# A change to a kernel

A Trainium2 kernel in Tile for eight cores. Each change is traced through the code before it is run; then its result is given, and at the end why.

## The inputs

From the reference program:

~~~python
kernel_name = 'mk_xattn_seq_d2_seqx_r8_ac713a'
~~~

The reference program's inputs, by name, type and shape, before any split over the cores:

~~~text
x: bfloat16 [128, 64, 128]
ctx_512: bfloat16 [128, 64, 64]
fside_BxSxS_0: bfloat16 [128, 64, 64]
L0_xattn_a_ln1_g: bfloat16 [128]
L0_xattn_a_ln1_b: bfloat16 [128]
L0_xattn_a_ln2_g: bfloat16 [64]
L0_xattn_a_ln2_b: bfloat16 [64]
L0_xattn_a_Wq: bfloat16 [128, 128]
L0_xattn_a_bq: bfloat16 [128]
L0_xattn_a_Wk: bfloat16 [64, 128]
L0_xattn_a_bk: bfloat16 [128]
L0_xattn_a_Wv: bfloat16 [64, 128]
L0_xattn_a_bv: bfloat16 [128]
L0_xattn_a_Wo: bfloat16 [128, 128]
L0_xattn_a_bo: bfloat16 [128]
L0_xattn_v_ln1_g: bfloat16 [128]
L0_xattn_v_ln1_b: bfloat16 [128]
L0_xattn_v_ln2_g: bfloat16 [64]
L0_xattn_v_ln2_b: bfloat16 [64]
L0_xattn_v_Wq: bfloat16 [128, 128]
L0_xattn_v_bq: bfloat16 [128]
L0_xattn_v_Wk: bfloat16 [64, 128]
L0_xattn_v_bk: bfloat16 [128]
L0_xattn_v_Wv: bfloat16 [64, 128]
L0_xattn_v_bv: bfloat16 [128]
L0_xattn_v_Wo: bfloat16 [128, 128]
L0_xattn_v_bo: bfloat16 [128]
L0_xattn_ln_g: bfloat16 [128]
L0_xattn_ln_b: bfloat16 [128]
L0_xattn_fc_W: bfloat16 [128, 128]
L0_xattn_fc_b: bfloat16 [128]
L1_xattn_Wq: bfloat16 [128, 128]
L1_xattn_bq: bfloat16 [128]
L1_xattn_Wk: bfloat16 [64, 128]
L1_xattn_bk: bfloat16 [128]
L1_xattn_Wv: bfloat16 [64, 128]
L1_xattn_bv: bfloat16 [128]
L1_xattn_Wo: bfloat16 [128, 128]
L1_xattn_bo: bfloat16 [128]
~~~

## The kernel

This version passes the check below. Parts that the changes do not touch are left out, as marked.

~~~python
from concourse import mybir
from concourse.libnrt import PhysicalAddress, get_dma_mask_from_physical, logical_to_physical_core_id
BF = mybir.dt.bfloat16
F32 = mybir.dt.float32
AF = mybir.ActivationFunctionType
OP = mybir.AluOpType
AX = mybir.AxisListType
ET = mybir.EngineType
G = 2
EPS = 1e-5
SCALE = 128.0 ** -0.5
LOOK = 60
WARM_AT = 5000
FILL_RATE = 1.9
# ... lines 15 to 26 stand in the diff
def input_shard_spec():
    a = ("core_a", "core_b", "hbm")
    return {"x": (a, None, None), "ctx_512": (a, None, None), "fside_BxSxS_0": (a, None, None)}
def kernel(tc, ins, outs):
    nc = tc.nc
    pe, act, dve, pool, sp = nc.tensor, nc.scalar, nc.vector, nc.gpsimd, nc.sync
    L0 = lambda n: ins["L0_xattn_" + n]
    L1 = lambda n: ins["L1_xattn_" + n]
# ... lines 35 to 42 left out
    ):
        cnt = [0]
        def S(shape, dt=BF, name=None):
            cnt[0] += 1
            return sb.tile(shape, dt, name="%s_%d" % (name or "t", cnt[0]))
        def PS(dt=F32):
            cnt[0] += 1
            return ps.tile([128, 512 if dt == F32 else 1024], dt, name="ps%d" % cnt[0], tag="rot")
        xs = [S([128, 4, 128], name="x") for _ in range(G)]
        cf = [S([128, 8, 64], name="cf") for _ in range(G)]
        c1 = [S([128, 4, 64], name="c1") for _ in range(G)]
        wq = [S([128, 128], name="wq") for _ in range(2)]
# ... lines 55 to 61 stand in the diff
            V[n] = S([128, 1], name=n)
        for n in ("boa", "fcb", "q1"):
            V[n] = S([128, 1], F32, name=n)
        V["bq"], V["bv"] = S([128, 2], name="bq"), S([128, 2], name="bv")
        xv = ins["x"][:, :, :].rearrange("b s d -> (b s) d")
        def load_x(e, g):
            e.dma_start(out=xs[g][:], in_=xv[512 * g:512 * g + 512, :].rearrange("(p t) d -> p t d", t=4))
        def load_a(e, g):
            e.dma_start(out=cf[g][0:64], in_=ins["ctx_512"][8 * g:8 * g + 8, :, :].rearrange("b k c -> k b c"))
# ... lines 71 to 77 stand in the diff
        pool.memset(ident[:], 0.0)
        pool.affine_select(out=ident[:], in_=ident[:], compare_op=OP.not_equal, fill=1.0, base=0,
                           pattern=[[-1, 128]], channel_multiplier=1)
        b2d = S([128, 2], name="b2d")
        dve.memset(b2d[:], 0.0)
        load_x(sp, 0)
        load_a(act, 0)
        load_v(sp, 0)
        ld(act, wk[0:64], L0("a_Wk")[:, :])
        ld(sp, wk[64:128], L0("v_Wk")[:, :])
        ld(pool, g2f[0:64], col(L0("a_ln2_g")))
        ld(pool, g2f[64:128], col(L0("v_ln2_g")))
        ld(sp, wq[0][:], L0("a_Wq")[:, :])
        ld(sp, wq[1][:], L0("v_Wq")[:, :])
# ... lines 92 to 94 left out
        ld(pool, V["b1v"][:], col(L0("v_ln1_b")))
        ld(pool, V["bq"][:, 0:1], col(L0("a_bq")))
        ld(pool, V["bq"][:, 1:2], col(L0("v_bq")))
        load_x(sp, 1)
        load_a(sp, 1)
        load_v(sp, 1)
        ld(sp, wv[0:64], L0("a_Wv")[:, :])
        ld(sp, wv[64:128], L0("v_Wv")[:, :])
        ld(sp, wo[0][:], L0("a_Wo")[:, :])
        ld(sp, wo[1][:], L0("v_Wo")[:, :])
        ld(pool, b2d[0:64, 0:1], col(L0("a_ln2_b")))
        ld(pool, b2d[64:128, 1:2], col(L0("v_ln2_b")))
        ld(pool, V["bv"][:, 0:1], col(L0("a_bv")))
        ld(pool, V["bv"][:, 1:2], col(L0("v_bv")))
# ... lines 109 to 121 stand in the diff
        ld(pool, V["v1"][:], col(L1("bv")))
        ld(pool, V["o1"][:], col(L1("bo")))
        eps = S([128, 1], F32, name="eps")
        dve.memset(eps[:], EPS)
        ones = S([128, 128], name="onesbd")
        dve.memset(ones[:], 0.0)
        dve.memset(ones[0:64, 0:64], 1.0)
        dve.memset(ones[64:128, 64:128], 1.0)
        cen = S([128, 128], name="cen")
        dve.scalar_tensor_tensor(cen[:], ones[:], -1.0 / 64, ident[:], op0=OP.mult, op1=OP.add)
        one = S([128, 128], name="one")
# ... lines 133 to 161 stand in the diff
            if alloc:
                wr.append(alloc)
                psum_tiles[alloc] = n
            if free:
                rd.append(free)
            def dep(m, war):
                if m is not n:
                    n.deps[m] = n.deps.get(m, True) and war
            for key in rd:
                for m in last_w.get(key, []):
                    dep(m, False)
                if key in psum_tiles:
                    for m in readers.get(key, []):
                        dep(m, False)
            for key in wr:
                for m in readers.get(key, []):
                    dep(m, True)
                for m in last_w.get(key, []):
                    dep(m, True)
            for key in rd:
                readers.setdefault(key, []).append(n)
            for key in wr:
                last_w[key] = [n]
                readers[key] = []
            nodes.append(n)
            return n
# ... lines 188 to 194 stand in the diff
            for n in nodes:
                for m in n.deps:
                    m.succ.append(n)
# ... lines 198 to 203 stand in the diff
            left = [n for n in nodes if n.eng != "dma"]
            done = set(n for n in nodes if n.eng == "dma")
            for n in done:
                n.end = n.at
            order, work = [], []
            while left:
                best = {}
                for n in left:
                    if any(m not in done for m in n.deps):
                        continue
                    if n.alloc and not slots[n.buf]:
                        continue
# ... lines 216 to 221 stand in the diff
                    _, t, eng = min(cand)
                    best.setdefault(eng, []).append((t, n))
                assert best, "no slot order"
                pick = None
                for eng, c in best.items():
                    t0 = min(t for t, _ in c)
                    t, n = max(((t, n) for t, n in c if t <= t0 + LOOK), key=lambda e: e[1].rank)
                    if pick is None or t < pick[0]:
                        pick = (t, n, eng)
                t, n, n.eng = pick
                n.start, n.end = t, t + dur_at(n, n.eng, t)
# ... lines 233 to 242 stand in the diff
                    slots[n.buf].remove(m)
                    holder[n.alloc] = n.buf
                if n.free:
                    slots[holder[n.free]].append(n.end + LAT[n.eng])
                done.add(n)
# ... lines 248 to 250 left out
        PT = {}
        scrap = pwarm.tile([128, 512], F32, name="scrap")
        def warm(n):
            mm(scrap[:, 0:n].rearrange("p (a b) -> p a b", b=128), ones[:], ones[:].unsqueeze(1).to_broadcast([128, n // 128, 128]))
        def run(order):
            for n in order:
                if n.alloc:
                    cnt[0] += 1
                    if n.buf == "rot":
                        PT[n.alloc] = ps.tile([128, 512], F32, name="ps%d" % cnt[0], tag="rot")
                    elif n.buf == "rotb":
                        PT[n.alloc] = ps.tile([128, 1024], BF, name="ps%d" % cnt[0], tag="rot")
                    else:
                        PT[n.alloc] = po.tile([128, 512], F32, name="o%d" % cnt[0])
                cols = n.fill
                while cols >= 128:
                    warm(min(cols // 128 * 128, 512))
                    cols -= 512
                n.opts[n.eng][1]()
        def arrive(key, at):
            n = N("dma", 0, None, w=key, at=at)
        ACTP = lambda n, ptr=0: 51 + n * 0.833 + 93 * ptr
        ACTS = lambda n, ptr=0: 93 + n * 0.833 + 93 * ptr
        DVE1 = lambda n: 66 + n * 1.04
        HS = [slice(0, 64), slice(64, 128)]
        bl = lambda t_, h: t_[:].rearrange("d (t h j pp) -> d h j t pp", t=4, h=2, j=4)[:, h]
        f2 = lambda ap: ap.rearrange("p a b -> p (a b)")
# ... lines 278 to 283 stand in the diff
        for key, at in ARRIVE.items():
            arrive(key, at)
        def rstd(key, st, m, n):
            r, q = S([128, m], F32), S([128, m], F32)
            if m <= 4:
# ... lines 289 to 291 left out
                N("act", 190, lambda: act.activation(q[:], mv[:, :, 1], AF.Ln, bias=eps[:, 0:1]),
                  r=" ".join(key + "v%d" % i for i in range(m)), w=key + "l")
            else:
                d, v = S([128, m], F32), S([128, m], F32)
                sk = " ".join(key + "st%d" % i for i in range(m))
                N("dve", 75, lambda: dve.tensor_tensor(d[:], st[:, :, 1], st[:, :, 4], op=OP.subtract), r=sk, w=key + "d")
                N("dve", 75, lambda: dve.tensor_tensor(v[:], st[:, :, 2], st[:, :, 5], op=OP.add), r=sk, w=key + "q")
                N("dve", 75, lambda: dve.scalar_tensor_tensor(d[:], d[:], n / 4.0, d[:], op0=OP.mult, op1=OP.mult),
                  r=key + "d", w=key + "d")
                N("dve", 75, lambda: dve.tensor_tensor(v[:], v[:], d[:], op=OP.add), r=key + "d", w=key + "q")
                N("act", 190, lambda: act.activation(q[:], v[:], AF.Ln, bias=eps[:, 0:1], scale=1.0 / n), r=key + "q", w=key + "l")
            N("act", 100, lambda: act.activation(r[:], q[:], AF.Exp, scale=-0.5), r=key + "l", w=key + "r")
            return r
        def scaled_T(key, src, srckey, r, out, out_eng):
            dg = S([128, 4, 128], name="dg")
            for t in range(4):
                SC(dg[:, t, :], ident[:], r[:, t:t + 1], key + "r ident", key + "dg%d" % t)
            for t in range(4):
                N("pe", 107, lambda t=t: mm(PT[key + "pt"][:, 128 * t:128 * t + 128], src[:, t, :], dg[:, t, :]),
# ... lines 311 to 317 stand in the diff
            st = S([128, 4, 6], F32)
            for t in range(4):
                N("dve", 202, lambda t=t: dve.bn_stats(st[:, t, :], xs[g][:, t, :]), r="X%d" % g, w=X + "st%d" % t)
            r = rstd(X, st, 4, 128)
            scaled_T(X, xs[g], "X%d" % g, r, B[g]["xT"], "act")
        def stage_xt(g):
            def f():
                for t in range(4):
                    tr(PT["xt%d" % g][:].bitcast(BF)[:, 128 * t:128 * t + 128], xs[g][:, t, :])
            N("pe", 430, f, r="X%d ident" % g, alloc="xt%d" % g)
            EV(B[g]["xt"][:], lambda: PT["xt%d" % g][:].bitcast(BF)[:, 0:512], 512, "xraw%d" % g, "xt%d" % g, True)
        def stage_c(g):
            C = "c%d" % g
            st = S([128, 8, 6], F32)
            for b in range(8):
                N("dve", 135, lambda b=b: dve.bn_stats(st[:, b, :], cf[g][:, b, :]), r="CA%d CV%d" % (g, g),
                  w=C + "st%d" % b)
# ... lines 335 to 359 stand in the diff
            for i in range(2):
                SC(wqg[:, i, :], wq[i][:], g1f[:, i:i + 1], "wq%s g1%d" % (("0", "1_")[i], i), "wqg%d" % i)
            for i in range(2):
                N("pe", 107, lambda i=i: mm(PT["pq"][:, 128 * i:128 * i + 128], wqg[:, i, :], cen1[:]), r="wqg%d ident" % i,
                  w="pq" if i else "", alloc=None if i else "pq")
            EV(f2(wqT[:]), lambda: PT["pq"][:, 0:256], 256, "wqT", "pq")
            def f():
                for i in range(2):
                    mm(PT["pm"][:, 64 * i:64 * i + 64], wqT[:, i, :], wkc[:, 64 * i:64 * i + 64])
            N("pe", 107, f, r="wqT wkc", alloc="pm")
            EV(W["mav"][:], lambda: PT["pm"][:, 0:128], 128, "mav", "pm")
            def f():
# ... lines 372 to 379 stand in the diff
            W["c0"], W["dc0"] = S([128, 1], F32), S([128, 128])
            W["vo"], W["voT"] = vv[:, 0:128], vv[:, 128:256]
            SC(wvg[:], wv[:], g2f[:, 0:1], "wva wvv g2", "wvg")
            N("pe", 107, lambda: mm(PT["pk2"][:, 0:128], wvg[:], cen[:]), r="wvg ident", alloc="pk2")
            EV(wvc[:], lambda: PT["pk2"][:, 0:128], 128, "wvc", "pk2")
            def f():
                for i in range(2):
# ... lines 387 to 393 stand in the diff
            def f():
                for i in range(2):
                    mm(PT["pc0"][:, 0:1], wo[i][:], vb[:, i:i + 1], start=i == 0, stop=i == 1)
            N("pe", 60, f, r="vb wo0 wo1_", alloc="pc0")
            N("dve", 130, lambda: dve.scalar_tensor_tensor(W["c0"][:], PT["pc0"][:, 0:1], V["boa"][:, 0:1], V["bov"][:], op0=OP.add,
                                                           op1=OP.add), r="boa bov", w="c0", free="pc0")
            SC(W["dc0"][:], ident[:], W["c0"][:, 0:1], "c0 ident", "dc0")
# ... lines 401 to 407 stand in the diff
                mm(PT["pw"][:, 0:128], cen1[:], wg[:])
                mm(PT["pw"][:, 128:256], wg[:], cen1[:])
            N("pe", 215, f, r="wg ident", alloc="pw")
            EV(wpp[:], lambda: PT["pw"][:, 0:256], 256, "wp", "pw")
# ... lines 412 to 426 stand in the diff
                mm(PT["pm2"][:, 64:128], W["voT"], W["m1"])
            N("pe", 107, f, r="wp vo m1", alloc="pm2")
            EV(W["wm1"][:], lambda: PT["pm2"][:, 0:128], 128, "wm1", "pm2")
            def f():
                mm(PT["pc1"][:, 0:1], fcw[:], V["lnb"][:])
                mm(PT["pc1"][:, 1:2], fcw[:], V["lnb"][:], start=True, stop=False)
                mm(PT["pc1"][:, 1:2], wo1[:], V["v1"][:], start=False, stop=True)
            N("pe", 90, f, r="fcw lnb wo1 v1", alloc="pc1")
            N("dve", 130, lambda: dve.scalar_tensor_tensor(ycol[:], PT["pc1"][:, 0:1], V["fcb"][:, 0:1], W["c0"][:], op0=OP.add,
                                                           op1=OP.add), r="pc1 fcb c0", w="ycol")
            N("dve", 130, lambda: dve.scalar_tensor_tensor(cfc[:], PT["pc1"][:, 1:2], V["fcb"][:, 0:1], V["o1"][:], op0=OP.add,
# ... lines 438 to 509 stand in the diff
            N("pe", 430, f, r="X%d ident" % g, alloc=K("O"), buf="o")
            N("pe", 430, lambda: mm(PT[K("O")][:].rearrange("p (t d) -> p t d", t=4), one[:],
                                    W["dc0"][:].unsqueeze(1).to_broadcast([128, 4, 128]), start=False, stop=False, skip=True),
              r="dc0", w=K("O"))
            st = S([128, 4, 6], F32)
            o = "o%d" % g
            for t in range(4):
                N("pe", 107, lambda t=t: mm(PT[K("O")][:, 128 * t:128 * t + 128], cT[:, 128 * t:128 * t + 128], W["vo"], start=False,
                                            stop=True, skip=True),
                  r=K("ctxT0") + " " + K("ctxT1") + " vo " + K("O"), w=K("O%d" % t))
            for t in range(4):
                N("dve", 198, lambda t=t: dve.bn_stats(st[:, t, :], PT[K("O")][:, 128 * t:128 * t + 128]), r=K("O%d" % t),
                  w=o + "st%d" % t)
            sk = " ".join(o + "st%d " % t + K("O%d" % t) for t in range(4))
            N("act", ACTP(512), lambda: act.copy(b["ob"][:].rearrange("p t d -> p (t d)"), PT[K("O")][:]), r=sk, w=K("ob"))
            r = rstd(o, st, 4, 128)
            scaled_T(o, b["ob"], K("ob"), r, b["oT"], "act")
        def stage_1(g):
            K0 = lambda n: "%s_%d" % (n, g)
            b = B[g]
# ... lines 530 to 612 stand in the diff
            stage_x(g)
            stage_c(g)
        prep_1()
        prep_2()
        prep_3()
        for g in range(G):
            stage_xt(g)
            stage_cT(g)
            stage_0(g)
# ... lines 622 to 634 stand in the diff
                    inc = 0
# ... lines 636 to 642 stand in the diff
~~~

## The check

Each version is built for the chip and then run in the instruction-level simulator with its race detector on. The run must end, and the outputs must be finite and agree with the reference within bounds. A version can fail by a data race, a semaphore race, a deadlock, NaN or inf, wrong values, a read of memory that it has not written, or a refusal by the build. The simulator fills memory that was never written with NaN and refuses most reads of bytes that still belong to an earlier tile. Tile gives a tile its slot at its first write; tiles of one tag take their slots in the order in which the code first writes them, while other ready work may be reordered; a deadlock over slots is found when the kernel is built.

## Change 1, to the kernel above

~~~diff
--- before.py
+++ after.py
@@ -15,12 +15,12 @@
 FILL_TO = 4300
 BONUS = [2500, 0]
 _HW = [("X0", 1), ("CA0", 2), ("CV0", 2), ("wka", 2), ("wkv", 2), ("wq0", 1), ("wq1_", 1), ("X1", 1), ("CA1", 2), ("CV1", 2), ("wva", 2),
-       ("wvv", 2), ("wo0", 1), ("wo1_", 1), ("wq1", 1), ("wk1", 2), ("fcw", 1), ("wv1", 2), ("wo1", 1), ("CB0", 2), ("CB1", 2)]
+       ("wvv", 2), ("wo0", 1), ("wo1_", 1), ("wq1", 1), ("wk1", 2), ("fcw", 1), ("wv1", 2), ("wo1", 1), ("CB0", 3), ("CB1", 3)]
 _SW = ["g2a", "g2", "g10", "g11", "b1a", "b1v", "bqa", "bqv", "b2a", "b2v", "bva", "bvv", "boa", "bov", "lng", "lnb", "fcb", "q1", "v1", "o1"]
 ARRIVE = {"ident": 1300, "ones": 700}
 _t = 50
 for _k, _n in _HW:
-    _t += 380 if _n == 1 else 550
+    _t += (0, 380, 550, 800)[_n]
     ARRIVE[_k] = _t + 2000
 for _i, _k in enumerate(_SW):
     ARRIVE[_k] = 3300 + 535 * _i
@@ -55,7 +55,7 @@
         wo = [S([128, 128], name="wo") for _ in range(2)]
         wk, wv = S([128, 128], name="wk"), S([128, 128], name="wv")
         fcw, wq1, wo1 = S([128, 128], name="fcw"), S([128, 128], name="wq1"), S([128, 128], name="wo1")
-        wk1, wv1 = S([64, 128], name="wk1"), S([64, 128], name="wv1")
+        wkv1 = S([128, 128], name="wkv1")
         V = {}
         g2f, g1f, lngf = S([128, 1], F32, name="g2f"), S([128, 2], F32, name="g1f"), S([128, 1], F32, name="lngf")
         for n in ("b1a", "b1v", "bov", "lnb", "v1", "o1"):
@@ -71,7 +71,9 @@
         def load_v(e, g):
             e.dma_start(out=cf[g][64:128], in_=ins["fside_BxSxS_0"][8 * g:8 * g + 8, :, :].rearrange("b k c -> k b c"))
         def load_c1(e, g):
-            e.dma_start(out=c1[g][64:128], in_=ins["ctx_512"][8 * g + 4:8 * g + 8, :, :].rearrange("b k c -> k b c"))
+            src = ins["ctx_512"][8 * g:8 * g + 8, :, :].rearrange("(s h j) k c -> h k s j c", s=2, h=2)[1]
+            for s in range(2):
+                e.dma_start(out=c1[g][64:128, 2 * s:2 * s + 2], in_=src[:, s])
         def ld(e, dst, src):
             e.dma_start(out=dst, in_=src)
         ident = S([128, 128], name="ident")
@@ -109,13 +111,13 @@
         ld(pool, V["boa"][:], col(L0("a_bo")))
         ld(pool, V["bov"][:], col(L0("v_bo")))
         ld(sp, wq1[:], L1("Wq")[:, :])
-        ld(sp, wk1[:], L1("Wk")[:, :])
+        ld(sp, wkv1[0:64], L1("Wk")[:, :])
         ld(sp, fcw[:], L0("fc_W")[:, :])
         ld(pool, lngf[:], col(L0("ln_g")))
         ld(pool, V["lnb"][:], col(L0("ln_b")))
         ld(pool, V["fcb"][:], col(L0("fc_b")))
         ld(pool, V["q1"][:], col(L1("bq")))
-        ld(sp, wv1[:], L1("Wv")[:, :])
+        ld(sp, wkv1[64:128], L1("Wv")[:, :])
         ld(sp, wo1[:], L1("Wo")[:, :])
         load_c1(sp, 0)
         load_c1(sp, 1)
@@ -133,29 +135,29 @@
         dve.memset(one[:], 1.0)
         cen1 = S([128, 128], name="cen1")
         dve.tensor_scalar(cen1[:], ident[:], -1.0 / 128, None, op0=OP.add)
-        sel = S([8, 8, 64], name="sel")
-        dve.tensor_copy(sel[:], ident[0:8, 0:8].unsqueeze(2).to_broadcast([8, 8, 64]))
         def mm(out, lhsT, rhs, start=True, stop=True, skip=False):
             pe.matmul(out, lhsT=lhsT, rhs=rhs, start=start, stop=stop, skip_group_check=skip)
         def tr(out, in_):
             k = in_.shape[0]
             pe.transpose(out, in_, ident[0:k, 0:k])
-        ov = outs[0][:, :, :].rearrange("b s d -> (b s) d").rearrange("(r g p s t) d -> g s p r (t d)", r=8, g=2, p=128, s=2)
-        mine = [S([128, 256], name="mine") for _ in range(2 * G)]
-        every = [S([128, 8, 256], name="every") for _ in range(2 * G)]
+        ov = outs[0][:, :, :].rearrange("b s d -> (b s) d").rearrange("(r g s p t) d -> g s p r (t d)", r=8, g=2, p=64, s=2)
+        PIECES = [(0, 0, 0, 512), (0, 1, 0, 512), (1, 0, 0, 512), (1, 1, 0, 256), (1, 1, 256, 256)]
+        mine = [S([128, n], name="mine") for _, _, _, n in PIECES]
+        every = [S([128, 8, n], name="every") for _, _, _, n in PIECES]
         pid = sp.partition_id()
         nodes, last_w, readers, psum_tiles = [], {}, {}, {}
         LAT = {"pe": 200, "act": 143, "dve": 130, "pool": 150, "dma": 0}
         class Node:
             pass
         SAME = {"pe": 0, "dve": 127, "act": 143, "pool": 60, "dma": 0}
-        def N(eng, dur, fn, r="", w="", alloc=None, free=None, bonus=0, at=0, buf="rot", alt=None, cols=None):
+        def N(eng, dur, fn, r="", w="", alloc=None, free=None, bonus=0, at=0, buf="rot", alt=None, cols=None, mode="A"):
             n = Node()
             n.opts = {eng: (dur, fn)}
             if alt:
                 n.opts[alt[0]] = alt[1:]
             n.eng = eng if len(n.opts) == 1 else None
             n.cols = dur if cols is None else cols
+            n.mode = mode
             n.alloc, n.free, n.buf, n.bonus, n.at = alloc, free, buf, bonus, at
             n.deps = {}
             rd, wr = r.split(), w.split()
@@ -188,7 +190,8 @@
         def wait(m, n_eng, war):
             return (0 if war else SAME[n_eng]) if m.eng == n_eng else LAT[m.eng]
         def dur_at(n, eng, t):
-            return n.opts[eng][0] * (0.62 if eng == "pe" and t > WARM_AT else 1)
+            d = n.opts[eng][0]
+            return d * (0.62 if t > WARM_AT else 1) + 109 * (n.mode[0] != n.mode[-1]) if eng == "pe" else d
         def schedule():
             for n in nodes:
                 n.succ = []
@@ -198,6 +201,7 @@
             for n in reversed(nodes):
                 eng, (dur, _) = min(n.opts.items(), key=lambda e: e[1][0])
                 n.rank = n.bonus + dur + max([(0 if eng == "pe" and "pe" in m.opts else LAT[eng]) + m.rank for m in n.succ], default=0)
+            last = "A"
             free = {"pe": 0, "act": 1400, "dve": 1400, "pool": 0}
             slots = {"rot": [0] * 5, "o": [0, 0]}
             holder = {}
@@ -216,6 +220,8 @@
                     cand = []
                     for eng in n.opts:
                         t = max([free[eng]] + [m.end + wait(m, eng, war) for m, war in n.deps.items()])
+                        if eng == "pe" and n.mode[0] != last:
+                            t = max(t, free[eng] + 109)
                         if n.alloc:
                             t = max(t, min(slots[n.buf]))
                         cand.append((t + dur_at(n, eng, t), t, eng))
@@ -233,10 +239,11 @@
                 n.fill = 0
                 if n.eng == "pe":
                     if t > WARM_AT:
-                        gap = int((t - free["pe"] - 60) * FILL_RATE)
+                        gap = int((t - free["pe"] - 60 - 109 * ((last != "A") + (n.mode[0] != "A"))) * FILL_RATE)
                         need = FILL_TO - sum(c for at, c in work if at > t - 3413)
                         n.fill = max(0, min(gap, need))
                     work.append((t, n.fill + n.cols))
+                    last = n.mode[-1]
                 free[n.eng] = n.end
                 if n.alloc:
                     m = min(slots[n.buf])
@@ -278,6 +285,9 @@
         def EV(out, src, n, w, free, half=False):
             N("act", ACTP(n), lambda: act.copy(out, src()), w=w, free=free,
               alt=("dve", 66 + n * (0.52 if half else 1.04), lambda: dve.tensor_copy(out, src())))
+        def EVB(out, src, n, bias, r, w, free):
+            N("act", ACTP(n, 1), lambda: act.activation(out, src(), AF.Identity, bias=bias), r=r, w=w, free=free,
+              alt=("dve", 125 + n * 1.04, lambda: dve.tensor_scalar(out, src(), bias, None, op0=OP.add)))
         def SC(out, src, scale, r, w):
             N("dve", 163, lambda: dve.tensor_scalar(out, src, scale, None, op0=OP.mult), r=r, w=w,
               alt=("act", 293, lambda: act.activation(out, src, AF.Copy, scale=scale)))
@@ -311,7 +321,7 @@
                   r=srckey + " " + key + "dg%d" % t, w=key + "pt" if t else "", alloc=None if t else key + "pt")
             EV(out[:], lambda: PT[key + "pt"][:], 512, key + "T", key + "pt")
         B = [{k: S(sh, name=k) for k, sh in dict(
-            xT=[128, 512], oT=[128, 512], xt=[128, 512], ch=[128, 4, 2, 64], chT=[128, 4, 128], cT=[128, 4, 64],
+            xT=[128, 512], oT=[128, 512], xt=[128, 512], ch=[128, 8, 64], chT=[128, 8, 64], cT=[128, 4, 64],
             ctxT=[128, 512], ob=[128, 4, 128]).items()} for _ in range(G)]
         def stage_x(g):
             X = "x%d" % g
@@ -335,25 +345,25 @@
             r = rstd(C, st, 8, 64)
             ch = B[g]["ch"]
             N("dve", 602, lambda: dve.tensor_tensor(
-                ch[:].rearrange("p j h c -> p h j c"), cf[g][:].rearrange("p (h j) c -> p h j c", h=2),
-                r[:].rearrange("p (h j) -> p h j", h=2).unsqueeze(3).to_broadcast([128, 2, 4, 64]), op=OP.mult),
+                ch[:], cf[g][:], r[:].unsqueeze(2).to_broadcast([128, 8, 64]), op=OP.mult),
               r=C + "r CA%d CV%d" % (g, g), w="ch%d" % g)
             def f():
-                for j in range(4):
-                    tr(PT[C + "p"][:].bitcast(BF)[:, 128 * j:128 * j + 128], ch[:, j, :, :].rearrange("p h c -> p (h c)"))
-            N("pe", 430, f, r="ch%d ident" % g, alloc=C + "p")
+                for j in range(8):
+                    for i in range(2):
+                        pe.transpose(PT[C + "p"][:].bitcast(BF)[HS[i], 64 * j:64 * j + 64], ch[HS[i], j, :], ident[HS[i], HS[i]])
+            N("pe", 430, f, r="ch%d ident" % g, alloc=C + "p", cols=215, mode="B")
             EV(f2(B[g]["chT"][:]), lambda: PT[C + "p"][:].bitcast(BF)[:, 0:512], 512, "chT%d" % g, C + "p", True)
         def stage_cT(g):
             C = "cr%d" % g
             def f():
                 for j in range(4):
                     for h in range(2):
-                        tr(PT[C][:].bitcast(BF)[HS[h], 64 * j:64 * j + 64], cf[g][0:64, 4 * h + j, :])
-            N("pe", 330, f, r="CA%d ident" % g, alloc=C)
+                        tr(PT[C][:].bitcast(BF)[HS[h], 64 * j:64 * j + 64], cf[g][0:64, j // 2 * 4 + 2 * h + j % 2, :])
+            N("pe", 215, f, r="CA%d ident" % g, alloc=C, cols=107, mode="B")
             EV(f2(B[g]["cT"][:]), lambda: PT[C][:].bitcast(BF)[:, 0:256], 256, "cT%d" % g, C, True)
         def prep_1():
             wkg, wkc, wqg, wqT = S([128, 128]), S([128, 128]), S([128, 2, 128]), S([128, 2, 128])
-            W["mav"], W["qb"], W["wkc"] = S([128, 128]), S([128, 2]), wkc
+            W["mav"], W["pb"], qb = S([128, 128]), S([128, 1], F32), S([128, 2])
             SC(wkg[:], wk[:], g2f[:, 0:1], "wka wkv g2", "wkg")
             N("pe", 107, lambda: mm(PT["pk"][:, 0:128], wkg[:], cen[:]), r="wkg ident", alloc="pk")
             EV(wkc[:], lambda: PT["pk"][:, 0:128], 128, "wkc", "pk")
@@ -372,8 +382,13 @@
                 for i, n in enumerate("av"):
                     mm(PT["pqb"][:, i:i + 1], wq[i][:], V["b1" + n][:])
             N("pe", 60, f, r="wq0 wq1_ b1a b1v", alloc="pqb")
-            N("dve", 69, lambda: dve.tensor_tensor(W["qb"][:], PT["pqb"][:, 0:2], V["bq"][:], op=OP.add), r="bqa bqv", w="qb",
-              free="pqb")
+            N("dve", 69, lambda: dve.tensor_tensor(qb[:], PT["pqb"][:, 0:2], V["bq"][:], op=OP.add), r="pqb bqa bqv", w="qb")
+            def f():
+                for i in range(2):
+                    mm(PT["pqb"][HS[i], 4:5], wkc[:, HS[i]], qb[:, i:i + 1])
+            N("pe", 60, f, r="qb wkc", w="pqb", mode="C", cols=2)
+            N("dve", 68, lambda: dve.tensor_copy(W["pb"][:], PT["pqb"][:, 4:5]), w="pb", free="pqb",
+              alt=("act", 52, lambda: act.copy(W["pb"][:], PT["pqb"][:, 4:5])))
         def prep_2():
             wvg, wvc, vv = S([128, 128]), S([128, 128]), S([128, 256])
             vb = S([128, 2])
@@ -387,7 +402,7 @@
                     mm(PT["pv"][:, 128 + 64 * i:192 + 64 * i], wo[i][:], wvc[:, 64 * i:64 * i + 64])
                 for i in range(2):
                     mm(PT["pv"][64 * i:64 * i + 64, 0:128], wvc[:, 64 * i:64 * i + 64], wo[i][:])
-            N("pe", 330, f, r="wvc wo0 wo1_", alloc="pv")
+            N("pe", 215, f, r="wvc wo0 wo1_", alloc="pv", mode="AC")
             EV(vv[:], lambda: PT["pv"][:, 0:256], 256, "vo", "pv")
             N("pe", 60, lambda: mm(PT["pvb"][:, 0:2], wv[:], b2d[:]), r="wva wvv b2a b2v", alloc="pvb")
             N("dve", 69, lambda: dve.tensor_tensor(vb[:], PT["pvb"][:, 0:2], V["bv"][:], op=OP.add), r="bva bvv", w="vb", free="pvb")
@@ -401,7 +416,7 @@
         def prep_3():
             wg, wpp, wT, mvo = S([128, 128]), S([128, 256]), S([128, 256]), S([128, 192])
             ycol, cfc, qb1 = S([128, 1]), S([128, 1], F32), S([128, 1])
-            W["wm1"], W["dc1"], W["qb1"], W["wk1T"] = S([128, 128]), S([128, 128]), qb1, wT[:, 128:192]
+            W["wm1"], W["dc1"], W["pb1"] = S([128, 128]), S([128, 128]), S([128, 1], F32)
             W["wp"], W["m1"], W["vo1"] = wpp[:, 0:128], mvo[:, 0:64], mvo[:, 64:192]
             SC(wg[:], fcw[:], lngf[:, 0:1], "fcw lng", "wg")
             def f():
@@ -412,15 +427,13 @@
             def f():
                 p = PT["pt1"][:].bitcast(BF)
                 tr(p[:, 0:128], wq1[:])
-                tr(p[:, 128:192], wk1[:])
-                tr(p[:, 192:256], wv1[:])
-            N("pe", 330, f, r="wq1 wk1 wv1 ident", alloc="pt1")
+                tr(p[:, 128:256], wkv1[:])
+            N("pe", 215, f, r="wq1 wk1 wv1 ident", alloc="pt1")
             EV(wT[:], lambda: PT["pt1"][:].bitcast(BF)[:, 0:256], 256, "wT", "pt1", True)
             def f():
                 mm(PT["pm1"][:, 0:64], wT[:, 0:128], wT[:, 128:192])
-                for h in range(2):
-                    mm(PT["pm1"][HS[h], 64:192], wT[:, 192:256], wo1[:])
-            N("pe", 270, f, r="wT wo1", alloc="pm1")
+                mm(PT["pm1"][:, 64:192], wT[:, 192:256].unsqueeze(1).to_broadcast([128, 2, 64]), wo1[:])
+            N("pe", 160, f, r="wT wo1", alloc="pm1")
             EV(mvo[:], lambda: PT["pm1"][:, 0:192], 192, "m1", "pm1")
             def f():
                 mm(PT["pm2"][:, 0:64], wpp[:, 128:256], W["m1"])
@@ -438,72 +451,65 @@
                                                            op1=OP.add), r="fcb o1", w="c1b", free="pc1")
             SC(W["dc1"][:], ident[:], cfc[:, 0:1], "c1b ident", "dc1")
             N("pe", 30, lambda: mm(PT["pqb1"][:, 0:1], wq1[:], ycol[:]), r="wq1 ycol", alloc="pqb1")
-            N("dve", 69, lambda: dve.tensor_scalar(qb1[:], PT["pqb1"][:, 0:1], V["q1"][:, 0:1], None, op0=OP.add), r="q1", w="qb1",
-              free="pqb1", alt=("act", 146, lambda: act.activation(qb1[:], PT["pqb1"][:, 0:1], AF.Identity, bias=V["q1"][:, 0:1])))
+            N("dve", 69, lambda: dve.tensor_scalar(qb1[:], PT["pqb1"][:, 0:1], V["q1"][:, 0:1], None, op0=OP.add), r="pqb1 q1",
+              w="qb1", alt=("act", 146, lambda: act.activation(qb1[:], PT["pqb1"][:, 0:1], AF.Identity, bias=V["q1"][:, 0:1])))
+            N("pe", 30, lambda: mm(PT["pqb1"][:, 4:5], wT[:, 128:192].unsqueeze(1).to_broadcast([128, 2, 64]), qb1[:]), r="wT qb1",
+              w="pqb1", cols=1)
+            N("dve", 68, lambda: dve.tensor_copy(W["pb1"][:], PT["pqb1"][:, 4:5]), w="pb1", free="pqb1",
+              alt=("act", 52, lambda: act.copy(W["pb1"][:], PT["pqb1"][:, 4:5])))
+        def softmax(K, m, pT, kT, kn, rT, rn, out, w):
+            n = 64 * m
+            ab = K("ab")
+            at = lambda j, o=0: slice(o + 64 * j, o + 64 * j + 64)
+            def f():
+                for j in range(m):
+                    for i in range(2):
+                        mm(PT[ab][HS[i], at(j)], pT[HS[i], j, :], kT(i, j), start=j == 0, stop=True, skip=True)
+            N("pe", 53 * m, f, r=rT, alloc=ab, cols=27 * m, mode="B")
+            nm = S([128, m])
+            N("dve", 66 + n * 1.04, lambda: dve.tensor_reduce(
+                nm[:], PT[ab][:, 0:n].rearrange("p (m k) -> p m k", k=64), axis=AX.X, op=OP.max, negate=True), r=ab, w=K("nm"))
+            def f():
+                for j in range(m):
+                    for i in range(2):
+                        mm(PT[ab][HS[i], at(j, n)], kT(i, j), pT[HS[i], j, :], start=False, stop=False, skip=True)
+            N("pe", 53 * m, f, r=rT, w=K("abT"), cols=27 * m, mode="B")
+            def f():
+                for j in range(m):
+                    for i in range(2):
+                        mm(PT[ab][HS[i], at(j, n)], nm[HS[i], j:j + 1].to_broadcast([64, 64]), ident[HS[i], HS[i]], start=False,
+                           stop=True, skip=True)
+            N("pe", 53 * m, f, r=K("nm") + " ident", w=K("abT"), cols=27 * m, mode="B")
+            eT, rz = S([128, m, 64], name="eT"), S([128, n], F32, name="rz")
+            N("act", ACTP(n), lambda: act.activation(f2(eT[:]), PT[ab][:, n:2 * n], AF.Exp, scale=SCALE), r=K("abT"), w=K("eT"),
+              free=ab)
+            pz = K("pz")
+            def f():
+                for i in range(2):
+                    mm(PT[pz][HS[i], 0:n], ones[HS[i], HS[i]], f2(eT[:])[HS[i]])
+            N("pe", 53 * m, f, r=K("eT"), alloc=pz, cols=27 * m, mode="B")
+            def f():
+                for j in range(m):
+                    for i in range(2):
+                        mm(PT[pz][HS[i], at(j, n)], kn(i, j), eT[HS[i], j, :])
+            N("pe", 53 * m, f, r=K("eT") + " " + rn, w=K("pv"), cols=27 * m, mode="B")
+            N("act", ACTP(n), lambda: act.activation(rz[:], PT[pz][:, 0:n], AF.Ln), r=pz, w=K("lz"))
+            N("act", ACTS(n), lambda: act.activation(rz[:], rz[:], AF.Exp, scale=-1.0), r=K("lz"), w=K("rz"))
+            v4 = lambda ap: ap.rearrange("p (j t u) -> p j t u", j=m, t=4)
+            N("dve", 66 + n * 1.04, lambda: dve.tensor_tensor(out, v4(PT[pz][:, n:2 * n]), v4(rz[:]), op=OP.mult),
+              r=K("rz") + " " + K("pv"), w=w, free=pz)
         def stage_0(g):
             K = lambda n: "%s_%d" % (n, g)
             b = B[g]
-            chT, ch = b["chT"], b["ch"]
-            pT = [S([128, 4, 64], name="pT%d" % i) for i in range(2)]
-            for i in range(2):
-                pk = K("pp%d" % i)
-                def f(i=i, pk=pk):
-                    for h in range(2):
-                        mm(PT[pk][HS[h], 0:256], W["wkc"][:, HS[i]], W["qb"][:, i:i + 1].to_broadcast([128, 256]), start=True,
-                           stop=False, skip=True)
-                N("pe", 215, f, r="wkc qb", alloc=pk)
-                def f(i=i, pk=pk):
-                    pp3 = PT[pk][:, 0:256].rearrange("p (j t u) -> p j t u", j=4, t=4)
-                    for h in range(2):
-                        mm(pp3[HS[h]], W["mav"][:, HS[i]], bl(b["xT"], h), start=False, stop=True, skip=True)
-                N("pe", 215, f, r="mav x%dT" % g, w=pk)
-                EV(f2(pT[i][:]), lambda pk=pk: PT[pk][:, 0:256], 256, K("pT%d" % i), pk)
-            for i in range(2):
-                def f(i=i):
-                    s4 = PT[K("sS")][:].rearrange("p (j a k) -> p j a k", j=4, a=2)
-                    for j in range(4):
-                        for h in range(2):
-                            mm(s4[HS[h], j, i], pT[i][HS[h], j, :], chT[HS[h], j, HS[i]])
-                N("pe", 215, f, r=K("pT%d" % i) + " chT%d" % g, alloc=None if i else K("sS"), w=K("sS") if i else "")
-            nm, nmT = S([128, 8]), S([8, 128])
-            N("dve", 598, lambda: dve.tensor_reduce(nm[:], PT[K("sS")][:].rearrange("p (m k) -> p m k", k=64), axis=AX.X, op=OP.max,
-                                                    negate=True), r=K("sS"), w=K("nm"))
-            sT = lambda h: PT[K("sT%d" % h)][:, 0:256].rearrange("p (j q) -> p j q", j=4)
-            for h in range(2):
-                def f(h=h):
-                    for i in range(2):
-                        for j in range(4):
-                            mm(sT(h)[HS[i], j], chT[HS[h], j, HS[i]], pT[i][HS[h], j, :], start=j == 0, stop=False, skip=True)
-                N("pe", 215, f, r=K("pT0") + " " + K("pT1") + " chT%d" % g, alloc=K("sT%d" % h))
-            N("pe", 107, lambda: tr(PT[K("sS")][:].bitcast(BF)[0:8, 0:128], nm[:]), r=K("nm") + " ident", w=K("sS"))
-            N("dve", 131, lambda: dve.tensor_copy(nmT[:], PT[K("sS")][:].bitcast(BF)[0:8, 0:128]), w=K("nmT"), free=K("sS"))
-            eT = S([128, 2, 4, 64], name="eT")
-            rz = S([128, 512], F32, name="rz")
             cT = b["ctxT"]
-            for h in range(2):
-                def f(h=h):
-                    for j in range(4):
-                        mm(sT(h)[:, j], sel[:, 2 * j:2 * j + 2, :].rearrange("p a k -> p (a k)"), nmT[:, HS[h]], start=False,
-                           stop=True, skip=True)
-                N("pe", 260, f, r=K("nmT") + " ident", w=K("sT%d" % h), cols=64)
-                N("act", ACTP(256), lambda h=h: act.activation(f2(eT[:, h]), PT[K("sT%d" % h)][:, 0:256], AF.Exp, scale=SCALE),
-                  w=K("eT%d" % h), free=K("sT%d" % h))
-            for h in range(2):
-                pz = K("pz%d" % h)
-                N("pe", 215, lambda h=h, pz=pz: mm(PT[pz][:, 0:256], ones[:], f2(eT[:, h])), r=K("eT%d" % h), alloc=pz)
-                def f(h=h, pz=pz):
-                    for j in range(4):
-                        for i in range(2):
-                            mm(PT[pz][HS[i], 256 + 64 * j:320 + 64 * j], ch[HS[i], j, h, :], eT[HS[i], h, j, :])
-                N("pe", 260, f, r=K("eT%d" % h) + " ch%d" % g, w=pz)
-                hs = slice(256 * h, 256 * h + 256)
-                N("act", ACTP(256), lambda hs=hs, pz=pz: act.activation(rz[:, hs], PT[pz][:, 0:256], AF.Ln), r=pz, w=K("lz%d" % h))
-                N("act", ACTS(256), lambda hs=hs: act.activation(rz[:, hs], rz[:, hs], AF.Exp, scale=-1.0), r=K("lz%d" % h),
-                  w=K("rz%d" % h))
-                N("dve", 335, lambda h=h, pz=pz, hs=hs: dve.tensor_tensor(
-                    bl(cT, h), PT[pz][:, 256:512].rearrange("p (j t u) -> p j t u", j=4, t=4),
-                    rz[:, hs].rearrange("p (j t u) -> p j t u", j=4, t=4), op=OP.mult),
-                  r=K("rz%d" % h), w=K("ctxT%d" % h), free=pz)
+            for s in range(2):
+                Ks = lambda n, s=s: "%s_0%d%d" % (n, g, s)
+                pT = S([128, 4, 64], name="pT")
+                N("pe", 215, lambda s=s, Ks=Ks: mm(PT[Ks("pp")][:, 0:256].rearrange("p (j t u) -> p j t u", j=4, t=4), W["mav"][:],
+                                                   bl(b["xT"], s)), r="mav x%dT" % g, alloc=Ks("pp"))
+                EVB(f2(pT[:]), lambda Ks=Ks: PT[Ks("pp")][:, 0:256], 256, W["pb"][:, 0:1], "pb", Ks("pT"), Ks("pp"))
+                softmax(Ks, 4, pT, lambda i, j, s=s: b["chT"][HS[i], 4 * s + j, :], lambda i, j, s=s: b["ch"][HS[i], 4 * s + j, :],
+                        Ks("pT") + " chT%d" % g, "ch%d" % g, bl(cT, s), K("ctxT%d" % s))
             def f():
                 O = PT[K("O")]
                 mm(O[:], ident[:], xs[g][:].rearrange("p t d -> p (t d)"), start=True, stop=False, skip=True)
@@ -530,83 +536,45 @@
             cT = b["cT"]
             O = lambda: PT[K0("O")]
             ot = [K0("O%d" % t) for t in range(4)]
-            c1T = S([128, 4, 4, 16], name="ctx1T")
             for t in range(4):
                 N("pe", 107, lambda t=t: mm(O()[:, 128 * t:128 * t + 128], b["oT"][:, 128 * t:128 * t + 128], W["wp"], start=False,
                                             stop=False, skip=True), r="o%dT wp" % g, w=ot[t])
-                N("pe", 107, lambda t=t: mm(O()[:, 128 * t:128 * t + 128], one[:], W["dc1"][:], start=False, stop=False, skip=True),
-                  r="dc1", w=ot[t])
-            for jp in range(2):
-                K = lambda n, jp=jp: "%s_1%d%d" % (n, g, jp)
-                js = slice(2 * jp, 2 * jp + 2)
-                def one_half(K, js, jp):
-                    pT = S([128, 2, 64], name="p1T")
-                    half = lambda t_, h: bl(t_, h)[:, js]
+            N("pe", 430, lambda: mm(O()[:].rearrange("p (t d) -> p t d", t=4),
+                                    one[:], W["dc1"][:].unsqueeze(1).to_broadcast([128, 4, 128]), start=False, stop=False,
+                                    skip=True), r="dc1", w=" ".join(ot))
+            for s in range(2):
+                def one_half(s, K):
+                    pT, c1T = S([128, 2, 64], name="p1T"), S([128, 4, 2, 16], name="ctx1T")
+                    half = lambda t_, h: bl(t_, s)[:, 2 * h:2 * h + 2]
                     pp3 = lambda: PT[K("pp")][:, 0:128].rearrange("p (j t u) -> p j t u", j=2, t=4)
                     def f():
-                        for h in range(2):
-                            mm(PT[K("pp")][HS[h], 0:128], W["wk1T"], W["qb1"][:].to_broadcast([128, 128]), start=True, stop=False,
-                               skip=True)
                         for w, src in ((W["m1"], b["xt"]), (W["wm1"][:, 64:128], b["ctxT"])):
                             for h in range(2):
-                                mm(pp3()[HS[h]], w, half(src, h), start=False, stop=False, skip=True)
-                    N("pe", 330, f, r="wT qb1 m1 wm1 xraw%d " % g + K0("ctxT0") + " " + K0("ctxT1"), alloc=K("pp"))
+                                mm(pp3()[HS[h]], w, half(src, h), start=w is W["m1"], stop=False, skip=True)
+                    N("pe", 215, f, r="m1 wm1 xraw%d " % g + K0("ctxT0") + " " + K0("ctxT1"), alloc=K("pp"), mode="C")
                     def f():
                         for h in range(2):
                             mm(pp3()[HS[h]], W["wm1"][:, 0:64], half(b["oT"], h), start=False, stop=True, skip=True)
-                    N("pe", 107, f, r="o%dT" % g, w=K("pp"))
-                    EV(f2(pT[:]), lambda: PT[K("pp")][:, 0:128], 128, K("pT"), K("pp"))
-                    def f():
-                        for i in range(2):
-                            for h in range(2):
-                                mm(PT[K("sS")][HS[h], 64 * i:64 * i + 64], pT[HS[h], i, :], cT[HS[h], 2 * jp + i, :])
-                    N("pe", 107, f, r=K("pT") + " cT%d" % g, alloc=K("sS"))
-                    nm, nmT = S([128, 2]), S([2, 128])
-                    N("dve", 200, lambda: dve.tensor_reduce(nm[:], PT[K("sS")][:, 0:128].rearrange("p (m k) -> p m k", k=64),
-                                                            axis=AX.X, op=OP.max, negate=True), r=K("sS"), w=K("nm"))
-                    s3 = lambda: PT[K("sT")][:, 0:128].rearrange("p (j q) -> p j q", j=2)
-                    def f():
-                        for i in range(2):
-                            for h in range(2):
-                                mm(s3()[HS[h], i], cT[HS[h], 2 * jp + i, :], pT[HS[h], i, :], start=i == 0, stop=False, skip=True)
-                    N("pe", 107, f, r=K("pT") + " cT%d" % g, alloc=K("sT"))
-                    N("pe", 107, lambda: tr(PT[K("sS")][:].bitcast(BF)[0:2, 0:128], nm[:]), r=K("nm") + " ident", w=K("sS"))
-                    EV(nmT[:], lambda: PT[K("sS")][:].bitcast(BF)[0:2, 0:128], 128, K("nmT"), K("sS"), True)
-                    def f():
-                        for i in range(2):
-                            for h in range(2):
-                                mm(s3()[HS[h], i], sel[0:2, i, :], nmT[:, HS[h]], start=False, stop=True, skip=True)
-                    N("pe", 160, f, r=K("nmT"), w=K("sT"), cols=32)
-                    eT = S([128, 2, 64], name="e1T")
-                    N("act", ACTP(128), lambda: act.activation(f2(eT[:]), PT[K("sT")][:, 0:128], AF.Exp, scale=SCALE), w=K("eT"),
-                      free=K("sT"))
-                    def f():
-                        mm(PT[K("pz")][:, 0:128], ones[:], f2(eT[:]))
-                        for i in range(2):
-                            j = 2 * jp + i
-                            mm(PT[K("pz")][0:64, 128 + 64 * i:192 + 64 * i], cf[g][0:64, j, :], eT[0:64, i, :])
-                            mm(PT[K("pz")][64:128, 128 + 64 * i:192 + 64 * i], c1[g][64:128, j, :], eT[64:128, i, :])
-                    N("pe", 270, f, r=K("eT") + " CA%d CB%d" % (g, g), alloc=K("pz"))
-                    rz = S([128, 128], F32, name="rz1")
-                    N("act", ACTP(128), lambda: act.activation(rz[:], PT[K("pz")][:, 0:128], AF.Ln), r=K("pz"), w=K("lz"))
-                    N("act", ACTS(128), lambda: act.activation(rz[:], rz[:], AF.Exp, scale=-1.0), r=K("lz"), w=K("rz"))
-                    N("dve", 200, lambda: dve.tensor_tensor(
-                        c1T[:, :, js].rearrange("p t j u -> p j t u"),
-                        PT[K("pz")][:, 128:256].rearrange("p (j t u) -> p j t u", j=2, t=4),
-                        rz[:].rearrange("p (j t u) -> p j t u", j=2, t=4), op=OP.mult), r=K("rz"), w=K("c1T"), free=K("pz"))
+                    N("pe", 107, f, r="o%dT" % g, w=K("pp"), mode="C")
+                    EVB(f2(pT[:]), lambda: PT[K("pp")][:, 0:128], 128, W["pb1"][:, 0:1], "pb1", K("pT"), K("pp"))
+                    nat = (lambda h, j: cf[g][0:64, 4 * s + j, :] if h == 0 else c1[g][64:128, 2 * s + j, :])
+                    softmax(K, 2, pT, lambda h, j: cT[HS[h], 2 * s + j, :], nat, K("pT") + " cT%d" % g, "CA%d CB%d" % (g, g),
+                            c1T[:].rearrange("p t j u -> p j t u"), K("c1T"))
                     def f():
                         for t in range(4):
                             for h in range(2):
-                                p0 = 64 * h + 32 * jp
-                                mm(O()[p0:p0 + 32, 128 * t:128 * t + 128], c1T[HS[h], t, js].rearrange("p j u -> p (j u)"),
+                                p0 = 64 * s + 32 * h
+                                mm(O()[p0:p0 + 32, 128 * t:128 * t + 128], c1T[HS[h], t].rearrange("p j u -> p (j u)"),
                                    W["vo1"][HS[h], :], start=False, stop=True, skip=True)
-                    N("pe", 430, f, r=K("c1T") + " m1", w=" ".join(ot))
-                one_half(K, js, jp)
-            for i in range(2):
-                fs = slice(256 * i, 256 * i + 256)
-                N("act", ACTP(256), lambda i=i, fs=fs: act.copy(mine[2 * g + i][:], O()[:, fs]), r=" ".join(ot),
-                  w="mine%d" % (2 * g + i), free=K0("O") if i else None, bonus=BONUS[g],
-                  alt=("dve", 332, lambda i=i, fs=fs: dve.tensor_copy(mine[2 * g + i][:], O()[:, fs])))
+                    N("pe", 430, f, r=K("c1T") + " m1 " + " ".join(ot), w=K("of"), cols=215, mode="D")
+                    for i, (pg, ps_, c0, n) in enumerate(PIECES):
+                        if (pg, ps_) == (g, s):
+                            rows = slice(64 * s, 64 * s + 64)
+                            N("act", ACTP(n), lambda i=i, c0=c0, n=n, rows=rows: act.copy(mine[i][rows], O()[rows, c0:c0 + n]),
+                              r=K("of"), w="mine%d" % i, bonus=BONUS[g],
+                              alt=("dve", DVE1(n), lambda i=i, c0=c0, n=n, rows=rows: dve.tensor_copy(mine[i][rows],
+                                                                                                      O()[rows, c0:c0 + n])))
+                one_half(s, lambda n, s=s: "%s_1%d%d" % (n, g, s))
         W = {}
         N("pe", 8 * 427, lambda: [warm(512) for _ in range(8)], r="ones", bonus=50000, cols=0)
         for g in range(G):
@@ -622,13 +590,14 @@
         for g in range(G):
             stage_1(g)
         run(schedule())
-        with tc.collective(replica_groups=[list(range(8))], shared_outs=[e[:] for e in every], sems=2 * G) as cc:
+        rows = [slice(64 * s, 64 * s + 64) for _, s, _, _ in PIECES]
+        with tc.collective(replica_groups=[list(range(8))], shared_outs=[e[r] for e, r in zip(every, rows)], sems=len(PIECES)) as cc:
             for arm in tc.SwitchCoreId([ET.Pool], n=256):
                 rank = arm.logical % 8
                 to = logical_to_physical_core_id(arm.logical - rank, arm.node_id_4, trn_type="TRN2")
                 pa = PhysicalAddress.from_phys(to)
-                for i in range(2 * G):
-                    cc.remote_dma(every[i][:, rank, :], mine[i][:], remote_sem=cc.sems[i],
+                for i, p in enumerate(rows):
+                    cc.remote_dma(every[i][p, rank, :], mine[i][p], remote_sem=cc.sems[i],
                                   dma_engine_mask=get_dma_mask_from_physical(arm.pa.phys, to),
                                   pid=pa.pnc, routing_id=pa.rid)
                 if rank == 0:
@@ -636,7 +605,7 @@
                     for r in range(8):
                         src = logical_to_physical_core_id(arm.logical + r, arm.node_id_4, trn_type="TRN2")
                         inc += bin(get_dma_mask_from_physical(src, to)).count("1")
-                    for i in range(2 * G):
-                        cc.wait_inc(cc.sems[i], inc, acquire=[every[i][:]])
-        for i in range(2 * G):
-            sp.dma_start(out=ov[i // 2, i % 2], in_=every[i][:], cond=pid == 0)
+                    for i, p in enumerate(rows):
+                        cc.wait_inc(cc.sems[i], inc, acquire=[every[i][p]])
+        for i, (g, s, c0, n) in enumerate(PIECES):
+            sp.dma_start(out=ov[g, s][:, :, c0:c0 + n], in_=every[i][rows[i]], cond=pid == 0)
~~~

### Trace

1. The hunks in order.
 - Arrival table: CB0/CB1 cost class 3; model times only.
 - `wk1`, `wv1` become one `wkv1` [128,128].
 - `load_c1`: two DMAs per g, batches with h=1.
 - Weight loads go to `wkv1` halves.
 - `sel` removed; `ov` splits rows as (r g s p t), p=64; `mine`/`every` follow five PIECES; `N` gains `mode`; cost terms in `dur_at` and the scheduler.
 - `EVB`: evacuation with a bias.
 - `ch` and `chT` become [128,8,64]; `stage_c` uses 64x64 transposes; `stage_cT` permutes batches.
 - `prep_1`/`prep_3`: bias columns `pb`, `pb1` through column 4 of `pqb`, `pqb1`; doubled stationary operands for `pm1` and `pb1`.
 - A shared `softmax` with PSUM tiles `ab` and `pz`; `stage_0` and `stage_1` loop over s.
 - Collective: five semaphores, half-partition slices.

2. Context rows in layer 1. `rearrange("(s h j) k c -> h k s j c", s=2, h=2)[1]` selects batch 4s+2+j, and `c1[g][64:128, 2 * s:2 * s + 2]` receives it. `cT` slot j, half h, holds `j // 2 * 4 + 2 * h + j % 2`: j=0,h=0 gives 0; j=1,h=1 gives 3; j=2,h=0 gives 4; j=3,h=1 gives 7. So `cT[HS[h], 2s+j]` is batch 4s+2h+j. Queries: `bl(t_, s)[:, 2*h:2*h+2]` is the same batch. Values: h=0 reads `cf[..., 4*s+j]`, h=1 reads `c1[..., 2*s+j]`, batch 4s+2+j. All agree.

3. Weights. `tr(p[:, 128:256], wkv1[:])` puts Wk transposed in 128:192 and Wv transposed in 192:256, which `wT[:, 128:192]` and `wT[:, 192:256]` read. Both halves of `wkv1` are loaded and the node reads wk1 and wv1. The doubled operand gives 128 output rows, both halves equal, as the removed loop over h gave. It is a stationary pattern of [128,2,64] with step 0. Its size is 128 columns on 128 partitions; dim 0 alone gives the partitions, as the SBUF page of the Trainium skill requires. The Trainium skill states no ban on a repeated stationary column, and whether the builder accepts a three-dimensional stationary pattern is not printed. This stays as residual risk.

4. Bias columns. `qb` reads `pqb` without freeing it; the PE node has `w="pqb"`, so it follows that reader. It writes `[HS[i],4:5]` with start, which clears bits but not data, and columns 0:2 are already consumed. The copy to `pb` frees the tile. The value is wkc half i against qb column i, matching the half i that `mav` produces. `pb1` follows the same pattern with `r="pqb1 q1"` on its reader. Both are float32 [128,1], which is legal as a bias on ScalarE and as a pointer scalar on VectorE.

5. Transposes. `PT[...][HS[i], 64*j:64*j+64]` from `ch[HS[i], j, :]` with `ident[HS[i], HS[i]]`: input rows 64i, output partitions 64i, 8*64 bf16 = 1024 bytes in a 2048-byte bank. Could row tiles 0 and 64 collide in one bank? The measured error on the PSUM page of the Trainium skill is for one bank x quadrant; i=0 writes quadrants 0-1 and i=1 writes 2-3. The quoted vendor guide is stricter, about the bank as a whole, so this rests on the measurement. Runs are even and aligned, so each pair of 2-byte slots fills its own word.

6. `ab`, m=4. S fills columns 0:256, S transposed 256:512: 512 fp32, one bank. `start=j == 0` clears each half's quadrants once (i=0, then i=1); j=1..3 overwrite clear columns. The transposed products with `start=False` overwrite clear columns and set bits; the `nm` products add. `nm` broadcast against `ident` gives nm[q] in every row k, as needed. For m=2 the columns are 0:128 and 128:256. Could the second group be queued before the first, whose start would then clear its bits? Both are TensorE instructions on one bank of one tile, for which Tile keeps queue order, so the order is the order in which `run` emits them.

7. Does the kernel's scheduler emit them so? The second node has `r=rT, w=K("abT")` with no read of `ab`, so no edge from the allocating node. Emitted first, `PT[ab]` would be a missing key and the build would stop. The same holds for `K("pv")` against `pz`. The first node's rank is larger: it leads through the reduce to the `nm` product, where the second leads there directly; `pz` leads through Ln and Exp to the multiply. With equal start times `key=lambda e: e[1].rank` picks the allocator. Its start is also bounded by a slot. The previous tile of the chain is freed at `n.end + LAT[n.eng]`, the same time its result becomes readable by PE, so a slot is due just then. Another chain could take it, with five slots shared by four layer-0 chains and the preparation; whether that occurs depends on the computed schedule. This is possible, not shown.

8. `pz`: sums in 0:n by half blocks of `ones`, products in n:2n. Later starts clear bits only, and nothing accumulates. The multiply reads `rz` and `pv` and frees `pz`; Ln is among its predecessors as a reader of `pz`. Exp frees `ab` after the reduce and both later PE groups. So slots are returned after every access.

9. Row tiles on O. `p0 = 64 * s + 32 * h` from rows `HS[h]`: (s,h) = (0,0) partitions 0-31, (0,1) 32-63, (1,0) 64-95, (1,1) 96-127. Each quadrant has one row tile, with M=32 and K=64. The partition is 64s+16(2h+j)+u, which is the query's own. `r=... + " ".join(ot)` puts it after `wp` and `dc1`, which themselves follow bn_stats and the `ob` copy. The pieces read `K("of")` for their own s.

10. O is no longer freed: `"o": [0, 0]` has two slots and two allocations, g=0 and g=1, so none is missing.

11. Output. Row = 1024r+512g+256s+4p+t, and O partition 64s+p carries rows 4(64s+p)+t; columns 128t+d match (t d). `ov[g, s][:, :, c0:c0+n]` is [64,8,n], equal to `every[i][rows[i]]`. Pieces 3 and 4 cover 0:256 and 256:512. `mine[i][rows]` is written before the send of the same rows; the unwritten half is never read.

12. Collective. Five semaphores, one per piece, each with one transfer per core; `inc` still sums mask bits over eight sources. A 64-partition transfer divides over a power-of-two engine count. Each wait acquires `every[i][p]` before the output DMA reads those bytes. `shared_outs` as partition slices is not confirmed by a printed line, but the sent, acquired and read slices are the same.

13. Leftovers. The printed remaining code has no use of `sel`, `W["qb"]`, `W["wkc"]` or `W["wk1T"]`. `w is W["m1"]` compares one stored object, so start is set for the first operand of each half only.

14. No certain fault was found. The riskiest new access is the second group into `ab`, closed by `start=j == 0` with queue order on PE, and by the higher rank of its allocating node. Remaining doubts are that missing edge, the stationary broadcast and the sliced shared outputs. The forecast is that the version passes.

Verdict before the run: it passes the check (chance of passing: 69 in 100).

### Result

The version was refused by the build.

~~~text
AssertionError: matmul: the stationary operand (lhsT) lowers to [[256, 128], [0, 2], [1, 64]], which must be a [K, M] pattern with exactly one free dimension (got 3 dims including the partition dim); slice or rearrange lhsT so its free dims merge (the compiler back end: "RHS AP can only have one free dimension")
~~~

## Trying a fix

The message's [[256, 128], [0, 2], [1, 64]] is `wT`, whose row is 256 elements, with two free dimensions where lhsT may have one. Change 1 wrote `.unsqueeze(1).to_broadcast([128, 2, 64])` over `wT[:, 192:256]` for `pm1` and over `wT[:, 128:192]` for `pqb1`; steps of 0 and 1 cannot merge. Step 3 left this open. One matmul per half `HS[h]`, as the removed `pm1` loop had, fills both halves without a further tile. The refusal hides the missing edge of step 7: the transposed products write only `K("abT")`, and the value products only `K("pv")`, so either may be emitted before `run` has made its tile. Their allocators have to write those keys too. Reading `ab` instead would also tie the products to the reduce, because readers of a PSUM key follow its earlier readers.

~~~diff
--- before.py
+++ after.py
@@ -433,6 +433,7 @@
             def f():
                 mm(PT["pm1"][:, 0:64], wT[:, 0:128], wT[:, 128:192])
-                mm(PT["pm1"][:, 64:192], wT[:, 192:256].unsqueeze(1).to_broadcast([128, 2, 64]), wo1[:])
-            N("pe", 160, f, r="wT wo1", alloc="pm1")
+                for h in range(2):
+                    mm(PT["pm1"][HS[h], 64:192], wT[:, 192:256], wo1[:])
+            N("pe", 160, f, r="wT wo1", alloc="pm1", mode="AC")
             EV(mvo[:], lambda: PT["pm1"][:, 0:192], 192, "m1", "pm1")
             def f():
@@ -454,6 +455,8 @@
             N("dve", 69, lambda: dve.tensor_scalar(qb1[:], PT["pqb1"][:, 0:1], V["q1"][:, 0:1], None, op0=OP.add), r="pqb1 q1",
               w="qb1", alt=("act", 146, lambda: act.activation(qb1[:], PT["pqb1"][:, 0:1], AF.Identity, bias=V["q1"][:, 0:1])))
-            N("pe", 30, lambda: mm(PT["pqb1"][:, 4:5], wT[:, 128:192].unsqueeze(1).to_broadcast([128, 2, 64]), qb1[:]), r="wT qb1",
-              w="pqb1", cols=1)
+            def f():
+                for h in range(2):
+                    mm(PT["pqb1"][HS[h], 4:5], wT[:, 128:192], qb1[:])
+            N("pe", 30, f, r="wT qb1", w="pqb1", mode="C", cols=1)
             N("dve", 68, lambda: dve.tensor_copy(W["pb1"][:], PT["pqb1"][:, 4:5]), w="pb1", free="pqb1",
               alt=("act", 52, lambda: act.copy(W["pb1"][:], PT["pqb1"][:, 4:5])))
@@ -466,5 +469,5 @@
                     for i in range(2):
                         mm(PT[ab][HS[i], at(j)], pT[HS[i], j, :], kT(i, j), start=j == 0, stop=True, skip=True)
-            N("pe", 53 * m, f, r=rT, alloc=ab, cols=27 * m, mode="B")
+            N("pe", 53 * m, f, r=rT, w=K("abT"), alloc=ab, cols=27 * m, mode="B")
             nm = S([128, m])
             N("dve", 66 + n * 1.04, lambda: dve.tensor_reduce(
@@ -488,5 +491,5 @@
                 for i in range(2):
                     mm(PT[pz][HS[i], 0:n], ones[HS[i], HS[i]], f2(eT[:])[HS[i]])
-            N("pe", 53 * m, f, r=K("eT"), alloc=pz, cols=27 * m, mode="B")
+            N("pe", 53 * m, f, r=K("eT"), w=K("pv"), alloc=pz, cols=27 * m, mode="B")
             def f():
                 for j in range(m):
~~~

Each lhsT from `wT` is now a plain slice, and both halves get the values the doubled operand meant. The second groups into `ab` and `pz` now follow their allocators through a shared key, so no tile is used before it exists and no late start clears their bits. The edges change the computed order, which could upset the slots. The sliced `shared_outs` and the half-partition sends are still untried and weigh most against a pass. Chance of passing: 75 in 100.

The patched version passed the check.

The run confirms the four edits together; the patched version was not run on a chip. It cures the fault for the check and gives up only the doubled operands. The two added keys order PE work that program correctness already required. No printed run shows the missing edge alone, so those two hunks are not proven needed by a run; their ground is the code.

## Why change 1 failed

The deciding rule comes from the message: lhsT must be a `[K, M]` pattern with exactly one free dimension, whatever its total of columns. Before the change, `pm1` met it by a plain slice and a loop over `HS[h]`, and `pqb1` had no column 4.

The second rule comes from `N`: order follows from shared keys alone, and a key given in `alloc` binds just the nodes that name it. A node without `alloc` is also not held back by `if n.alloc and not slots[n.buf]:`. While no slot is listed, the allocator is skipped, but its partner, once its own inputs are ready, is not. The removed code named the tile's own key in the later writers, such as `w=K("sT%d" % h)` and `w=pz`, which protected them.

On a chip. The build refuses this version, so no program exists and nothing reaches a chip.

The trace in hindsight. Step 3 reached the operand, named it "a stationary pattern of [128,2,64] with step 0", and then counted total columns and partitions instead of free dimensions. Step 14 forecast a pass with that open. Step 4 said that `pb1` "follows the same pattern" as `pb`. That holds for the keys but not for the stationary operand: `pqb` takes a plain slice of `wkc` for each half, while `pqb1` takes one broadcast of `wT`, and step 4 did not come back to the question that step 3 had left open.

The printed code gave a warning: the removed stationary `sel[:, 2 * j:2 * j + 2, :].rearrange("p a k -> p (a k)")` and the changed version's own `c1T[HS[h], t].rearrange("p j u -> p (j u)")` merge their free dimensions first. The three-dimensional `ones[:].unsqueeze(1)` in `warm` is a moving operand. The stationary `nm[HS[i], j:j + 1].to_broadcast([64, 64])`, which the patched version keeps, has step 0 but a single free dimension.

Step 7 found the missing edges, then leaned on rank. Rank compares nodes that are candidates, and an allocator without a listed slot is not one. A required order needs a key, whichever schedule is computed.

To carry over. When a change replaces per-half matmuls by one with a broadcast stationary operand, write out the lowered [step, count] pairs: this builder takes one free dimension there, and a zero-step repeat in front of a run of 64 cannot merge. Where a node uses a tile that another allocates, see that a shared key, or a chain of keys through other nodes, puts it after the allocating node; a higher rank is no order.
